# A change to a kernel

A Trainium2 kernel in raw Bass. Each change is traced through the code before it is run; then its result is given, and at the end why.

## The inputs

From the reference program:

~~~python
kernel_name = 'mk_gnn_preln_d2_gnn_r8_fe1c5e'
~~~

The reference program's inputs, by name, type and shape:

~~~text
x: float32 [6250, 128]
src: int32 [206250]
dst: int32 [206250]
edge_attr_128: float32 [206250, 128]
L0_gnn_W: float32 [128, 128]
L0_gnn_b: float32 [128]
L0_gnn_gamma: float32 [128]
L0_gnn_beta: float32 [128]
L1_gnn_u: float32 [64, 128]
L1_gnn_W1: float32 [384, 128]
L1_gnn_b1: float32 [128]
L1_gnn_W2: float32 [128, 128]
L1_gnn_b2: float32 [128]
L1_gnn_W3: float32 [128, 128]
L1_gnn_b3: float32 [128]
~~~

## The kernel

This version passes the check below. Parts that the changes do not touch are left out, as marked.

~~~python
from contextlib import ExitStack
import concourse.bass as bass
from concourse import mybir
F32 = mybir.dt.float32
F32R = mybir.dt.float32r
BF16 = mybir.dt.bfloat16
F16 = mybir.dt.float16
I32 = mybir.dt.int32
ALU = mybir.AluOpType
ACT = mybir.ActivationFunctionType
AX = mybir.AxisListType
P = 128
TILE = 128
GT = 4
W = 32
WT = 8
CG = 4
CT = CG * GT
WC = 96
DPI = 2
# ... lines 21 to 30 left out
def gnn_kernel(nc, x, src, dst, edge_attr, w_gcn, b_gcn, gamma, beta, u, w1, b1, w2, b2, w3, b3, out):
    N, D = x.shape
    E = src.shape[0]
    assert D == P and WT * CT == P
    NC = 512
    BC = NC // P
    NB = -(-N // P)
    CHUNKS = -(-NB // BC)
    FB = N // P
    TAILN = N - FB * P
    GE = GT * TILE
    FULL = E // GE
# ... lines 43 to 45 left out
    GG = STEPS * NG1
# ... lines 47 to 49 left out
    COUNTED = 6 * CG
    DS = -(-(FULL + 1) // COUNTED)
    NGP = max(NG, DS * COUNTED)
    QUADS = NGP // CG
# ... lines 54 to 62 stand in the diff
        return min(BC, NB - c * BC)
    table = nc.dram_tensor("scaled_h_table", (NB * P, P), F32, kind="Internal").ap()
    src_rows = src[0:FULL * GE].rearrange("(g e) -> g e", e=GE)
    dst_rows = dst[0:FULL * GE].rearrange("(g e) -> g e", e=GE)
# ... lines 67 to 73 left out
    with ExitStack() as ctx:
        def sb(name, shape, dt=F32, scope=ctx):
            return scope.enter_context(nc.sbuf_tensor(name, shape, dt))
        def bank(name, shape, scope):
            return scope.enter_context(nc.psum_tensor(name, shape, F32))
        def sem(name, scope):
            return scope.enter_context(nc.semaphore(name))
        def chained(v, steps):
            count = [0]
            def link(ins):
                count[0] += 1
                ins.then_inc(steps, 1)
                v.wait_ge(steps, count[0])
            return link
        dinv = sb("dinv", [P, NB])
        table_sb = sb("table_sb", [P, NB, 2, P], F32R)
        acc = sb("acc", [P, 2, AW])
        mean = sb("mean", [P, NB])
        var = sb("var", [P, NB])
        rstd = sb("rstd", [P, NB])
        shift = sb("shift", [P, NB])
# ... lines 95 to 111 left out
        ident = sb("ident", [P, P])
        ones_row = sb("ones_row", [1, P])
        ones_col = sb("ones_col", [P, 1], BF16)
        eps_col = sb("eps_col", [P, 1])
# ... lines 116 to 120 left out
        B_GCN, GAMMA, BETA, B1, B2, U = (cols[:, k:k + 1] for k in range(6))
        b1u = sb("b1u", [P, 1])
        bn = sb("bn", [P, 8])
        def layer_norm_stats(v, link, stats, var_ready, root_ready, norm_ready):
# ... lines 125 to 131 left out
            v.scalar_tensor_tensor(out=var[:], in0=rstd[:], scalar=1.0 / P, in1=shift[:],
                                   op0=ALU.mult, op1=ALU.add).then_inc(var_ready, 1)
            v.wait_ge(root_ready, 1)
            link(v.reciprocal(rstd[:], rstd[:]))
            v.scalar_tensor_tensor(out=shift[:], in0=mean[:], scalar=-1.0, in1=rstd[:],
# ... lines 137 to 145 stand in the diff
            raw_last = sb("raw_last", [1, GE], I32, scope)
            last_f = sb("last_f", [1, GE], scope=scope)
# ... lines 148 to 161 left out
            minus_start = sb("minus_start", [1, DCH], scope=scope)
            lo_int = sb("lo_int", [P, DG, GT], I32, scope)
# ... lines 164 to 173 stand in the diff
            ps_row = bank("ps_row", [P, 512], scope)
# ... lines 175 to 185 stand in the diff
                return min(P, FULL + 1 - c * P)
            turns = [("dst", c, True) for c in range(RC)] + [("dst", c, False) for c in range(RD, RC)]
            DST_TURNS = len(turns)
            turns += [("src", c, True) for c in range(RD + 1)] + [("src", c, False) for c in range(RD, RC)]
            def dense_part(c):
                first = max(0, GG - c * P)
                return first, c * P + first - GG
            with nc.Block() as block:
                @block.sync
                def _(sp):
                    last = FULL - (RC - 1) * P
# ... lines 197 to 202 left out
                    sp.dma_start(xs[:, 0:FB, :], x_full).then_inc(x_in, 16)
                    sp.wait_ge(zeroed, 1)
                    sp.dma_start(xs[0:TAILN, FB, :], x[FB * P:N, :]).then_inc(x_in, 16)
                    sp.dma_start(w_raw[:], w_gcn).then_inc(w_in, 16)
                    for k, vec in enumerate((b_gcn, gamma, beta, b1, b2)):
                        sp.dma_start(cols[:, k:k + 1], vec.rearrange("(p a) -> p a", a=1)).then_inc(w_in, 16)
                    sp.dma_start(U, u[0:1, :].rearrange("a p -> p a")).then_inc(w_in, 16)
                    sp.dma_start(w1_sb[:], w1.rearrange("(k p) n -> p k n", p=P)).then_inc(w_in, 16)
                    sp.dma_start(w2_sb[:], w2).then_inc(w_in, 16)
                    sp.dma_start(w3_sb[:], w3).then_inc(w_in, 16)
                    sp.dma_start(b3_row[:], b3.rearrange("(a n) -> a n", a=1)).then_inc(w_in, 16)
                    sp.wait_ge(dst_cast, 2)
                    sp.dma_start(edge_f[last:last + 1, RC - 1, :], last_f[:]).then_inc(last_put, 16)
                    load_rows(src_rows, src_in)
                    sp.dma_start(raw[last:last + 1, RC - 1, :], src_last).then_inc(src_in, 16)
# ... lines 218 to 220 left out
                def _(pool):
                    pool.memset(xs[:, FB:NB, :], 0.0).then_inc(zeroed, 1)
                    pool.memset(ident[:], 0.0).then_inc(consts, 1)
                    pool.wait_ge(consts, 1)
                    pool.affine_select(out=ident[:], in_=ident[:], compare_op=ALU.not_equal, fill=1.0, base=0,
                                       pattern=[[-1, P]], channel_multiplier=1).then_inc(ident_ok, 1)
                    for target, pattern in ((iota_c, [[1, WC]]), (iota_lo, [[1, P]]), (iota_key, [[1, KEYS]]),
                                            (nodes_row, [[0, CT], [1, WT]]), (wide_nodes_row, [[0, CG], [1, W]])):
                        pool.iota(target[:], pattern, base=0, channel_multiplier=0,
                                  allow_small_or_imprecise_dtypes=True).then_inc(consts, 1)
                    pool.memset(ones_row[:], 1.0).then_inc(consts, 1)
                    pool.memset(ones_col[:], 1.0).then_inc(consts, 1)
                    pool.wait_ge(consts, CONSTS)
                @block.vector
                def _(v):
# ... lines 236 to 281 left out
                    def save_dst(t):
                        _, c, grouped = turns[t]
                        v.wait_ge(turned, t + 1)
                        if grouped:
                            target, first = rel[:, c * P:c * P + rows(c), :], 0
                        else:
                            first, place = dense_part(c)
# ... lines 289 to 303 left out
                    for c in range(RD, RC):
                        v.wait_ge(rows_t, 4 + c - RD)
                        first, place = dense_part(c)
# ... lines 307 to 326 left out
                    v.tensor_scalar(starts[:, 0:STEPS, NG1:NGS],
                                    group_rows[:, 0, GG:NG].rearrange("a (s g) -> a s g", g=NG2), -float(W), None,
                                    ALU.add).then_inc(limits, 1)
# ... lines 330 to 342 left out
                    v.tensor_scalar(drel[:], drel[:], float(WT), None, ALU.add)
                    v.wait_ge(spread, 2 + SPREADS)
                    v.tensor_scalar(prel0[:], ps_small[:, 0:DCH], -float(WT), None, ALU.add)
# ... lines 346 to 380 stand in the diff
                def _(act):
                    act.wait_ge(src_in, 16 * (RC + 1))
# ... lines 383 to 387 left out
                    for t in range(DST_TURNS, len(turns)):
                        _, c, grouped = turns[t]
                        act.wait_ge(turned, t + 1)
                        if grouped:
                            n = min(P, GG - c * P)
                            first, target = 0, src_t[:, c * P:c * P + n, :]
                        else:
                            first, place = dense_part(c)
                            n = rows(c)
                            target = lo_int[:, place:place + n - first, :]
# ... lines 398 to 421 stand in the diff
                        _, c, grouped = turns[t]
                        if t >= 2:
# ... lines 424 to 475 left out
                    pe.wait_ge(w_in, 16 * W_LOADS)
                    pe.wait_ge(spread_read, -(-DT // 512) + 1)
                    pe.transpose(ps_small[:, 128:256], w_raw[:], ident[:]).then_inc(w_turned, 1)
# ... lines 479 to 500 stand in the diff
        passes = nc.snap(span // W + 1)
        chunk_passes = nc.snap(chunk_span // WC + 1)
        def group_hot(v, target, g, count, node_type_iota):
            offsets = rel[:, bass.ds(g, count), :].rearrange("p g t -> p (g t)")
            return v.tensor_tensor(target, offsets.unsqueeze(2).to_broadcast([P, count * GT, W]),
                                   node_type_iota.unsqueeze(1).to_broadcast([P, count * GT, W]), ALU.is_equal)
        with ExitStack() as scope:
# ... lines 508 to 510 left out
            block_hot = sb("block_hot", [P, 2, QS, NB], F16, scope)
            tally = sb("tally", [P, 2, QS], scope=scope)
            node_int = sb("node_int", [P, 2, QUADS], I32, scope)
            node_low = sb("node_low", [P, QUADS], scope=scope)
# ... lines 515 to 527 stand in the diff
                        for s in (hot_ready, counted, tallied, weighed, placed, deg_step):
                            v.sem_clear(s)
                        link = chained(v, deg_step)
                        v.tensor_scalar(rel[:], rel[:], -float(W), None, ALU.add)
                        link(v.tensor_scalar(window_node[:], window_node[:], float(W), None, ALU.add))
                        link(v.tensor_copy(node_int[:, 0, :], window_node[:]))
                        v.tensor_single_scalar(node_int[:, 1, :], node_int[:, 0, :], 7, ALU.logical_shift_right)
                        link(v.tensor_single_scalar(node_int[:, 0, :], node_int[:, 0, :], P - 1, ALU.bitwise_and))
                        v.tensor_copy(node_low[:], node_int[:, 0, :])
                        v.tensor_copy(node_block[:], node_int[:, 1, :])
                with nc.Block() as block:
                    @block.vector
                    def _(v):
                        def make_hot(s, b, reuse):
# ... lines 542 to 545 left out
                            v.tensor_tensor(hot[b][:].rearrange("p t g n -> p g t n"),
                                            offsets.unsqueeze(3).to_broadcast(whole),
                                            iota_c[:, 0:W].unsqueeze(1).unsqueeze(1).to_broadcast(whole),
                                            ALU.is_equal).then_inc(hot_ready, 1)
# ... lines 550 to 571 left out
                        for s in range((DS - 1) // 2 * 2, DS):
                            if s + 1 < DS:
                                make_hot(s + 1, (s + 1) % 2, True)
# ... lines 575 to 582 stand in the diff
                                pe.wait_ge(tallied, s - 1)
                            for k in range(QS):
                                for t in range(GT):
                                    ins = pe.matmul(ps_tally[b][:, k:k + 1], hot[b][:, t, k * CG:(k + 1) * CG, :].rearrange("p g n -> p (g n)"),
                                                    ones_col[:], start=(t == 0), stop=(t == GT - 1))
                            ins.then_inc(counted, 1)
                        def place(s, b, first=False, last=False):
                            pe.wait_ge(weighed, s + 1)
                            for k in range(QS):
# ... lines 592 to 616 stand in the diff
            deg_root, dinv_ok, h_back, row_ready, high_ready, low_ready = (
                sem(n, scope) for n in ("deg_root", "dinv_ok", "h_back", "row_ready", "high_ready",
                                        "low_ready"))
            row_out = [sem(f"row_out{k}", scope) for k in range(2)]
            with nc.Block() as block:
                @block.tensor
                def _(pe):
                    for c in range(CHUNKS):
                        if c >= 2:
                            pe.wait_ge(row_ready, c - 1)
                        for k in range(width(c)):
                            b = c * BC + k
                            ins = pe.transpose(ps_rows[c % 2][:, k, :], h_t[:, b * P:(b + 1) * P], ident[:])
                        ins.then_inc(h_back, 1)
                @block.scalar
                def _(act):
                    act.activation(dinv[:], dinv[:], ACT.Sqrt, bias=1.0).then_inc(deg_root, 1)
                    for c in range(CHUNKS):
                        n = width(c)
                        act.wait_ge(row_ready, c + 1)
                        act.copy(table_sb[:, c * BC:c * BC + n, 0, :], row_ring[:, c % 2, 0:n, :])\
                           .then_inc(high_ready, 1)
                @block.vector
                def _(v):
                    v.wait_ge(deg_root, 1)
                    v.reciprocal(dinv[:], dinv[:]).then_inc(dinv_ok, 1)
# ... lines 643 to 662 left out
                def _(sp):
                    for c in range(CHUNKS):
                        n = width(c)
                        sp.wait_ge(row_ready, c + 1)
                        sp.dma_start(table_blocks[:, c * BC:c * BC + n, :], row_ring[:, c % 2, 0:n, :])\
                          .then_inc(row_out[c % 2], 16)
                    for k in range(2):
                        sp.wait_ge(row_out[k], 16 * ((CHUNKS - k + 1) // 2))
# ... lines 671 to 673 left out
        ITEMS = PHASE * DPI
        NI = len(ITEMS)
# ... lines 676 to 680 left out
        CHNK = [j for j in range(NI) if ITEMS[j] == "c"]
# ... lines 682 to 685 left out
        def group_of(j, s):
            return s * NG1 + GATH.index(j) if j in GATH else GG + s * NG2 + DENSE.index(j)
        with ExitStack() as scope:
            counts_sb = [sb(f"counts_sb{k}", [P, NB, P], F32R, scope) for k in range(2)]
            lo_hot = sb("lo_hot", [P, HOTS, P], BF16, scope)
            key_hot = sb("key_hot", [P, HOTS, KEYS], BF16, scope)
            group_hots = sb("group_hots", [P, 2, GT, W], scope=scope)
            chunk_hot = sb("chunk_hot", [P, WC], scope=scope)
            product = sb("product", [P, 2, 2 * P], scope=scope)
            attr = sb("attr", [P, ATTRS, GT * P], scope=scope)
            gathered = sb("gathered", [P, GATHERS, GT, P], scope=scope)
            index = sb("index", [P, NG1, GT], I32, scope)
            ps_counts = [bank(f"ps_counts{k}", [P, 2, 512], scope) for k in range(2)]
            ps_product = [bank(f"ps_product{k}", [P, 512], scope) for k in range(2)]
            ps_sums = [bank(f"ps_sums{k}", [P, 512], scope) for k in range(2)]
            tile_moved, moved, hot_ready, built, saved, multiplied, product_ready, index_ready, gathers_open = (
                sem(n, scope) for n in ("tile_moved", "moved", "hot_ready", "built", "saved", "multiplied",
                                        "product_ready", "index_ready", "gathers_open"))
            attr_in = [sem(f"attr_in{k}", scope) for k in range(ATTRS)]
            gather_in = [sem(f"gather_in{k}", scope) for k in range(NG1)]
            item_hot = [sem(f"item_hot{j}", scope) for j in range(NI)]
            summed = [sem(f"summed{j}", scope) for j in range(NI)]
            added = [sem(f"added{j}", scope) for j in range(NI)]
            per_pass = (moved, hot_ready, built, saved, multiplied, product_ready, index_ready, gathers_open,
                        *attr_in, *gather_in, *item_hot, *summed, *added)
            def need(eng, semaphore, count):
                if not isinstance(count, int) or count > 0:
                    eng.wait_ge(semaphore, count)
            def nth(j, s):
                return s if ITEMS[j] == "c" else s + 1
            def before(j, k, s):
                if isinstance(s, int) and s == 0:
                    while j >= k and ITEMS[j - k] == "c":
                        k += k
                    return [(j - k, 1)] if j >= k else []
                i, t = (j - k, s) if j >= k else (j - k + NI, s - 1)
                return [(i, nth(i, t))]
            with nc.Block() as block:
                @block.gpsimd
                def _(pool):
                    pool.memset(acc[:, 0, :], 0.0)
                @block.vector
                def _(v):
                    v.memset(acc[:, 1, :], 0.0)
            with nc.Fori(0, passes):
                with nc.Block() as block:
                    @block.vector
                    def _(v):
                        v.sem_clear(tile_moved)
                        link = chained(v, tile_moved)
                        v.tensor_scalar(drel[:], drel[:], -float(WT), None, ALU.add)
# ... lines 737 to 749 left out
                with nc.Fori(0, chunk_passes):
                    with nc.Block() as block:
                        @block.vector
                        def _(v):
                            for s in per_pass:
                                v.sem_clear(s)
                            v.tensor_scalar(rel[:], rel[:], -float(W), None, ALU.add)
                            v.tensor_scalar(prel[:], prel[:], -float(WC), None, ALU.add)
                            v.tensor_scalar(starts[:, :, 0:NGS], starts[:, :, 0:NGS], float(W), None, ALU.add)
                            v.tensor_scalar(starts[:, 1:, NGS:NGS + DPI], starts[:, 1:, NGS:NGS + DPI], float(WC),
                                            None, ALU.add).then_inc(moved, 1)
                            v.wait_ge(moved, 1)
                            v.tensor_scalar(starts_int[:], starts[:], float(N), None, ALU.min)
                    with nc.Block() as block:
                        @block.sync
                        def _(sp):
                            def step(s):
# ... lines 767 to 782 left out
                        def _(pool):
                            def step(s):
                                for k in range(NG1):
                                    pool.wait_ge(index_ready, s * NG1 + k + 1)
                                    if k >= GATHERS:
                                        pool.wait_ge(summed[GATH[k - GATHERS]], s + 1)
                                    else:
                                        need(pool, summed[GATH[k - GATHERS]], s)
                                    pool.sem_inc(gathers_open, 1)
# ... lines 792 to 800 left out
                        def _(act):
                            def next_index(s, k):
                                need(act, gather_in[k], s * 16 * GT)
                                g = src_t[:, bass.ds(s * NG1 + k, 1), :].rearrange("p a t -> p (a t)")
                                act.copy(index[:, k, :], g).then_inc(index_ready, 1)
                            def save_product(s, phase):
                                need(act, multiplied, s * DPI + phase - 1)
                                need(act, summed[CHNK[phase]], s - 1)
                                act.copy(product[:, phase, :], ps_product[phase][:, 0:2 * P]).then_inc(product_ready, 1)
                            def step(s):
                                for pair in range(DPI * CT // 2):
                                    phase, q = divmod(2 * pair, CT)
                                    act.wait_ge(built, s * DPI * CT + 2 * pair + 2)
                                    if q == 0:
                                        need(act, multiplied, s * DPI + phase - 1)
                                    act.copy(
# ... lines 817 to 819 left out
                                    ).then_inc(saved, 1)
# ... lines 821 to 832 left out
                            for phase in range(DPI):
                                save_product(STEPS, phase)
                        @block.vector
                        def _(v):
                            regs = [v.alloc_register(f"start{k}") for k in range(NGS + DPI)]
                            def load_starts(s):
                                v.load(regs, starts_int[0:1, bass.ds(s, 1), 0:NGS + DPI].rearrange("a s g -> a (s g)"))
                            def chunk_item(s, j):
                                prev = prel[:, bass.ds(s * DPI + CHNK.index(j) - DPI, 1)]
                                v.tensor_scalar(chunk_hot[:], iota_c[:], prev, None, ALU.is_equal)\
                                 .then_inc(item_hot[j], 1)
                            def add_item(s, j, after):
                                for i, count in after:
                                    v.wait_ge(added[i], count)
                                v.wait_ge(summed[j], nth(j, s))
# ... lines 848 to 856 left out
                                v.tensor_tensor(win, win, new, ALU.add).then_inc(added[j], 1)
                            def step(s):
                                zero = isinstance(s, int) and s == 0
                                load_starts(s)
                                for q in range(DPI * CT):
# ... lines 862 to 866 left out
                                    v.tensor_scalar(key_hot[:, q % HOTS, :], iota_key[:],
                                                    key[:].rearrange("p g t -> p (g t)")[:, tile], None,
                                                    ALU.is_equal).then_inc(hot_ready, 1)
                                    if q in AT:
                                        j = AT.index(q)
                                        if not (zero and ITEMS[j] == "c"):
                                            for i, count in before(j, 2, s):
                                                v.wait_ge(summed[i], count)
# ... lines 875 to 888 left out
                            last = NI - 1
                            v.wait_ge(summed[last], STEPS)
# ... lines 891 to 895 left out
                        def _(pe):
                            def multiply(s, phase, blocks):
                                b = 1 - phase
                                if blocks[0] == 0:
                                    pe.wait_ge(saved, (s * DPI + phase) * (CT // 2))
                                    need(pe, product_ready, s * DPI + phase - 2)
                                for h in blocks:
                                    ins = pe.matmul(ps_product[b][:, 0:2 * P], counts_sb[b][:, h, :],
                                                    table_sb[:, h, :, :].rearrange("p a f -> p (a f)"),
                                                    start=(h == 0), stop=(h == NB - 1))
                                if blocks[-1] == NB - 1:
                                    ins.then_inc(multiplied, 1)
                            def sum_chunk(s, j):
                                phase = CHNK.index(j)
                                pe.wait_ge(product_ready, s * DPI + phase - 1)
                                pe.wait_ge(item_hot[j], nth(j, s))
                                for half in range(2):
                                    ins = pe.matmul(ps_sums[j % 2][:, 0:WC], product[:, phase, half * P:(half + 1) * P],
                                                    chunk_hot[:], start=(half == 0), stop=(half == 1))
                                ins.then_inc(summed[j], 1)
                            def sum_group(s, j):
                                e = ATTR.index(j)
                                ps = ps_sums[j % 2]
                                pe.wait_ge(item_hot[j], s + 1)
                                pe.wait_ge(attr_in[e % ATTRS], 16 * (s * (len(ATTR) // ATTRS) + e // ATTRS + 1))
                                for t in range(GT):
# ... lines 922 to 929 left out
                                ins.then_inc(summed[j], 1)
                            def step(s):
                                zero = isinstance(s, int) and s == 0
                                for q in range(DPI * CT):
                                    phase, slot = divmod(q, CT)
                                    if q % 2 == 0:
                                        need(pe, saved, s * (DPI * CT // 2) + q // 2 - 1)
                                    pe.wait_ge(hot_ready, s * DPI * CT + q + 1)
                                    pe.matmul(ps_counts[q // 2 % 2][:, q % 2, 0:KEYS], lo_hot[:, q % HOTS, :],
                                              key_hot[:, q % HOTS, :], start=True, stop=True).then_inc(built, 1)
                                    if slot in BLOCKS_AT and not (zero and phase == 0):
                                        multiply(s, phase, BLOCKS_AT[slot])
                                    if q in AT:
# ... lines 943 to 945 left out
                                        for i, count in before(j, 2, s):
                                            pe.wait_ge(added[i], count)
# ... lines 948 to 960 left out
        with ExitStack() as scope:
            def ring(name):
                return sb(name, [P, 2, NC], scope=scope)
            xs = sb("xs2", [P, NB, P], scope=scope)
# ... lines 965 to 968 left out
            ps_turn, ps_1, ps_2, ps_3 = ([bank(f"ps_{n}{k}", [P, NC], scope) for k in range(2)]
# ... lines 970 to 981 left out
            with nc.Block() as block:
                @block.sync
                def _(sp):
                    for c in range(CHUNKS - 1):
                        sp.dma_start(xs[:, c * BC:(c + 1) * BC, :], x_full[:, c * BC:(c + 1) * BC, :])\
                          .then_inc(x_in[c], 16)
                    sp.wait_ge(zeroed, 1)
                    sp.dma_start(xs[0:TAILN, FB, :], x[FB * P:N, :]).then_inc(x_in[CHUNKS - 1], 16)
                    for c in range(CHUNKS):
                        sp.wait_ge(y_ready, c + 1)
                        rows_of = y_ring[:, c % 2, :].rearrange("p (b f) -> p b f", b=BC)
                        if c < CHUNKS - 1:
                            sp.dma_start(out_full[:, c * BC:(c + 1) * BC, :], rows_of).then_inc(y_out[c % 2], 16)
                        else:
                            sp.dma_start(out[FB * P:N, :], rows_of[0:TAILN, 0, :]).then_inc(y_out[c % 2], 16)
                    for k in range(2):
                        sp.wait_ge(y_out[k], 16 * ((CHUNKS - k + 1) // 2))
                @block.gpsimd
                def _(pool):
                    pool.memset(xs[:, FB, :], 0.0).then_inc(zeroed, 1)
                    for c in range(CHUNKS):
                        n = width(c)
                        if c >= 2:
                            pool.wait_ge(conv_ready, c - 1)
                        parts = table_sb[:, c * BC:c * BC + n, :, :].bitcast(F32)
                        pool.tensor_tensor(slot(self_ring, c).rearrange("p (b f) -> p b f", b=n), parts[:, :, 0, :],
                                           parts[:, :, 1, :], ALU.add).then_inc(self_ready, 1)
                @block.vector
                def _(v):
# ... lines 1011 to 1044 left out
                def _(act):
                    for c in range(CHUNKS):
# ... lines 1047 to 1049 left out
                        for k in range(width(c)):
                            b = c * BC + k
                            part = slice(k * P, (k + 1) * P)
                            ins = act.activation(relu_ring[:, c % 2, part], conv_ring[:, c % 2, part], ACT.Relu,
                                                 scale=dinv[:, b:b + 1])
# ... lines 1055 to 1058 left out
                    for s in range(CHUNKS + 2):
                        if s < CHUNKS:
                            if s >= 2:
                                act.wait_ge(h2_turned, s - 1)
                            for k in range(width(s)):
                                n = s * BC + k
                                ins = act.activation(h2_ring[:, s % 2, k * P:(k + 1) * P], xs[:, n, :], ACT.Relu,
                                                     scale=rstd[:, n:n + 1], bias=shift[:, n:n + 1])
# ... lines 1067 to 1082 left out
                def _(pe):
# ... lines 1084 to 1149 left out
~~~

## The check

Each version is built for the chip and then run in the instruction-level simulator with its race detector on. The run must end, and the outputs must be finite and agree with the reference within bounds. A version can fail by a data race, a semaphore race, a deadlock, NaN or inf, wrong values, a read of memory that it has not written, or a refusal by the build. The simulator fills memory that was never written with NaN and refuses most reads of bytes that still belong to an earlier tile.

## Change 1, to the kernel above

~~~diff
--- before.py
+++ after.py
@@ -54,9 +54,8 @@
     RC = -(-NG // P)
     RD = GG // P
     AW = N + WC
-    BNC = 250
     KEYS = NB * WT
-    assert N % BNC == 0 and E % GE and FB == NB - 1 == (CHUNKS - 1) * BC and AW >= NB * P and NB <= P
+    assert E % GE and FB == NB - 1 == (CHUNKS - 1) * BC and AW >= NB * P and NB <= P
     assert 3 * RC * GE <= NB * P and RC * P <= 512 and KEYS <= 512
     assert NGS % ATTRS == 0 and NG1 % GATHERS == 0
     def width(c):
@@ -137,9 +136,14 @@
                                    op0=ALU.mult, op1=ALU.mult).then_inc(norm_ready, 1)
         early = ExitStack()
         h_t = sb("h_t", [P, NB * P], scope=early)
+        linear = ExitStack()
+        space = acc[:].rearrange("p a n -> p (a n)")
+        xs = space[:, 0:NB * P].rearrange("p (b f) -> p b f", f=P)
+        wg_t = sb("wg_t", [P, P], scope=linear)
+        h_ring = sb("h_ring", [P, 2, BC, P], scope=linear)
+        ht_ring = sb("ht_ring", [P, 2, NC], scope=linear)
+        sums = sb("sums", [P, 2, CHUNKS + 1], scope=linear)
         with ExitStack() as scope:
-            space = acc[:].rearrange("p a n -> p (a n)")
-            xs = space[:, 0:NB * P].rearrange("p (b f) -> p b f", f=P)
             raw, edge_f, unmasked = (space[:, NB * P + k * RC * GE:NB * P + (k + 1) * RC * GE]
                                      .rearrange("p (c e) -> p c e", c=RC) for k in range(3))
             raw = raw.bitcast(I32)
@@ -164,10 +168,6 @@
             hi_int = sb("hi_int", [P, DG, GT], I32, scope)
             stats = sb("stats", [P, NB, 6], scope=scope)
             w_raw = sb("w_raw", [P, P], scope=scope)
-            wg_t = sb("wg_t", [P, P], scope=scope)
-            h_ring = sb("h_ring", [P, 2, BC, P], scope=scope)
-            ht_ring = sb("ht_ring", [P, 2, NC], scope=scope)
-            bstats = sb("bstats", [P, N // BNC, 6], scope=scope)
             turn = [bank(f"turn{k}", [P, GT, P], scope) for k in range(2)]
             ps_turn = [bank(f"ps_turn{k}", [P, BC, P], scope) for k in range(2)]
             ps_lin = [bank(f"ps_lin{k}", [P, NC], scope) for k in range(2)]
@@ -175,11 +175,10 @@
             ps_small = bank("ps_small", [P, 512], scope)
             (x_in, dst_in, src_in, last_in, w_in, dst_cast, src_cast, last_put, zeroed, ident_ok, consts, turned,
              dst_read, src_read, limits, rows_t, spread, spread_read, dve_step, var_ok, root_ok, norm_ok,
-             h_ready, h_turned, ht_ready, lin_ready, lin_saved, w_turned, wg_ready, b1u_done, bvar_ok, broot_ok
-             ) = (sem(n, scope) for n in
+             w_turned, b1u_done) = (sem(n, scope) for n in
                   "x_in dst_in src_in last_in w_in dst_cast src_cast last_put zeroed ident_ok consts turned "
                   "dst_read src_read limits rows_t spread spread_read ln_step var_ok root_ok norm_ok "
-                  "h_ready h_turned ht_ready lin_ready lin_saved w_turned wg_ready b1u_done bvar_ok broot_ok".split())
+                  "w_turned b1u_done".split())
             W_LOADS = 11
             CONSTS = 8
             def rows(c):
@@ -346,35 +345,17 @@
                     v.tensor_scalar(window_node[:], ps_small[:, 256:256 + QUADS], -float(W), None, ALU.add)\
                      .then_inc(spread_read, 1)
                     v.wait_ge(w_turned, 1)
-                    v.tensor_copy(wg_t[:], ps_small[:, 128:256]).then_inc(wg_ready, 1)
+                    v.tensor_copy(wg_t[:], ps_small[:, 128:256])
                     v.wait_ge(x_in, 32)
                     for b in range(NB):
                         ins = v.bn_stats(stats[:, b, :], xs[:, b, :])
                     link(ins)
                     layer_norm_stats(v, link, stats, var_ok, root_ok, norm_ok)
-                    for c in range(CHUNKS):
-                        n = width(c)
-                        v.wait_ge(h_turned, c + 1)
-                        if c >= 2:
-                            v.wait_ge(lin_ready, c - 1)
-                        v.tensor_copy(ht_ring[:, c % 2, 0:n * P], ps_turn[c % 2][:, 0:n, :].rearrange(
-                            "p b n -> p (b n)")).then_inc(ht_ready, 1)
                     v.wait_ge(src_read, len(turns) - DST_TURNS)
                     link(v.tensor_single_scalar(hi_int[:], lo_int[:], 7, ALU.logical_shift_right))
                     link(v.tensor_single_scalar(lo_int[:], lo_int[:], P - 1, ALU.bitwise_and))
                     v.tensor_copy(src_lo[:], lo_int[:])
                     v.tensor_scalar(src_hi[:], hi_int[:], float(WT), None, ALU.mult)
-                    v.wait_ge(lin_saved, CHUNKS)
-                    for c in range(N // BNC):
-                        ins = v.bn_stats(bstats[:, c, :], h_t[:, c * BNC:(c + 1) * BNC])
-                    link(ins)
-                    v.bn_aggr(bn[:, 0:2], bstats[:].rearrange("p c s -> p (c s)")).then_inc(bvar_ok, 1)
-                    v.wait_ge(broot_ok, 1)
-                    link(v.reciprocal(bn[:, 3:4], bn[:, 2:3]))
-                    link(v.tensor_tensor(bn[:, 4:5], bn[:, 3:4], GAMMA, ALU.mult))
-                    link(v.tensor_tensor(bn[:, 5:6], bn[:, 0:1], bn[:, 4:5], ALU.mult))
-                    link(v.tensor_tensor(bn[:, 6:7], BETA, bn[:, 5:6], ALU.subtract))
-                    v.tensor_scalar(h_t[:], h_t[:], bn[:, 4:5], bn[:, 6:7], ALU.mult, ALU.add)
                     v.wait_ge(b1u_done, 1)
                     v.tensor_tensor(b1u[:], ps_small[:, 448:449], B1, ALU.add)
                 @block.scalar
@@ -398,24 +379,6 @@
                         act.copy(target.rearrange("p g t -> p t g"), turn[t % 2][:, :, first:n]).then_inc(src_read, 1)
                     act.wait_ge(var_ok, 1)
                     act.activation(rstd[:], var[:], ACT.Sqrt, bias=eps_col[:]).then_inc(root_ok, 1)
-                    act.wait_ge(norm_ok, 1)
-                    act.wait_ge(w_in, 16 * W_LOADS)
-                    for c in range(CHUNKS + 1):
-                        if c < CHUNKS:
-                            if c >= 2:
-                                act.wait_ge(h_turned, c - 1)
-                            for k in range(width(c)):
-                                n = c * BC + k
-                                ins = act.activation(h_ring[:, c % 2, k, :], xs[:, n, :], ACT.Relu,
-                                                     scale=rstd[:, n:n + 1], bias=shift[:, n:n + 1])
-                            ins.then_inc(h_ready, 1)
-                        if c >= 1:
-                            n = width(c - 1) * P
-                            act.wait_ge(lin_ready, c)
-                            act.activation(h_t[:, (c - 1) * NC:(c - 1) * NC + n], ps_lin[(c - 1) % 2][:, 0:n],
-                                           ACT.Identity, bias=B_GCN).then_inc(lin_saved, 1)
-                    act.wait_ge(bvar_ok, 1)
-                    act.activation(bn[:, 2:3], bn[:, 1:2], ACT.Sqrt, bias=eps_col[:]).then_inc(broot_ok, 1)
                 @block.tensor
                 def _(pe):
                     def turn_rows(t):
@@ -479,22 +442,6 @@
                     pe.wait_ge(src_cast, 1)
                     for t in range(DST_TURNS, len(turns)):
                         turn_rows(t)
-                    pe.wait_ge(wg_ready, 1)
-                    for c in range(CHUNKS + 1):
-                        if c < CHUNKS:
-                            pe.wait_ge(h_ready, c + 1)
-                            if c >= 2:
-                                pe.wait_ge(ht_ready, c - 1)
-                            for k in range(width(c)):
-                                ins = pe.transpose(ps_turn[c % 2][:, k, :], h_ring[:, c % 2, k, :], ident[:])
-                            ins.then_inc(h_turned, 1)
-                        if c >= 1:
-                            n = width(c - 1) * P
-                            pe.wait_ge(ht_ready, c)
-                            if c >= 3:
-                                pe.wait_ge(lin_saved, c - 2)
-                            pe.matmul(ps_lin[(c - 1) % 2][:, 0:n], wg_t[:], ht_ring[:, (c - 1) % 2, 0:n], start=True,
-                                      stop=True).then_inc(lin_ready, 1)
                     pe.matmul(ps_small[:, 448:449], w1_sb[:, 2, :], U, start=True, stop=True).then_inc(b1u_done, 1)
         span = nc.values_load(span_int[0:1, 0:1], min_val=0, max_val=N * (W // WT))
         chunk_span = nc.values_load(span_int[0:1, 1:2], min_val=0, max_val=N)
@@ -515,13 +462,17 @@
             node_block = sb("node_block", [P, QUADS], scope=scope)
             ps_tally = [bank(f"ps_tally{k}", [P, 512], scope) for k in range(2)]
             ps_degree = bank("ps_degree", [P, 512], scope)
+            ps_turn = [bank(f"ps_h{k}", [P, NC], scope) for k in range(2)]
+            ps_lin = [bank(f"ps_linear{k}", [P, NC], scope) for k in range(2)]
             hot_ready, counted, tallied, weighed, placed, deg_step = (
                 sem(f"deg_{n}", scope) for n in ("hot", "counted", "tallied", "weighed", "placed", "step"))
+            h_ready, h_turned, ht_ready, lin_ready, lin_saved, bn_step = (
+                sem(f"lin_{n}", scope) for n in ("h_ready", "h_turned", "ht_ready", "lin_ready", "saved", "step"))
             with nc.Block() as block:
                 @block.vector
                 def _(v):
                     v.memset(dinv[:], 0.0)
-            with nc.Fori(0, passes):
+            def degree_pass(with_linear):
                 with nc.Block() as block:
                     @block.vector
                     def _(v):
@@ -575,8 +526,60 @@
                             weigh(s, s % 2, True)
                         v.wait_ge(placed, DS)
                         v.tensor_tensor(dinv[:], dinv[:], ps_degree[:, 0:NB], ALU.add)
+                    if with_linear:
+                        @block.scalar
+                        def _(act):
+                            link = chained(act, bn_step)
+                            for c in range(CHUNKS + 2):
+                                if c < CHUNKS:
+                                    if c >= 2:
+                                        act.wait_ge(h_turned, c - 1)
+                                    for k in range(width(c)):
+                                        n = c * BC + k
+                                        ins = act.activation(h_ring[:, c % 2, k, :], xs[:, n, :], ACT.Relu,
+                                                             scale=rstd[:, n:n + 1], bias=shift[:, n:n + 1])
+                                    ins.then_inc(h_ready, 1)
+                                if 1 <= c <= CHUNKS:
+                                    n = width(c - 1) * P
+                                    act.wait_ge(h_turned, c)
+                                    if c >= 3:
+                                        act.wait_ge(lin_ready, c - 2)
+                                    act.copy(ht_ring[:, (c - 1) % 2, 0:n], ps_turn[(c - 1) % 2][:, 0:n])\
+                                       .then_inc(ht_ready, 1)
+                                if c >= 2:
+                                    k = c - 2
+                                    act.wait_ge(lin_ready, k + 1)
+                                    act.activation(h_t[:, k * NC:min(N, (k + 1) * NC)],
+                                                   ps_lin[k % 2][:, 0:min(N, (k + 1) * NC) - k * NC], ACT.Identity,
+                                                   bias=B_GCN, accum_out=sums[:, 0, k:k + 1]).then_inc(lin_saved, 1)
+                            act.wait_ge(lin_saved, CHUNKS)
+                            link(act.activation(sums[:, 0, 0:CHUNKS], sums[:, 0, 0:CHUNKS], ACT.Identity,
+                                                scale=-1.0 / N, accum_out=bn[:, 0:1]))
+                            act.wait_ge(lin_ready, CHUNKS)
+                            for k in range(CHUNKS):
+                                ins = act.activation(ht_ring[:, 0, 0:min(N, (k + 1) * NC) - k * NC],
+                                                     h_t[:, k * NC:min(N, (k + 1) * NC)], ACT.Square,
+                                                     bias=bn[:, 0:1], accum_out=sums[:, 1, k:k + 1])
+                                link(ins)
+                            act.activation(sums[:, 1, 0:CHUNKS], sums[:, 1, 0:CHUNKS], ACT.Identity,
+                                           scale=1.0 / N, accum_out=bn[:, 1:2])
                     @block.tensor
                     def _(pe):
+                        def turn_h(c):
+                            pe.wait_ge(h_ready, c + 1)
+                            if c >= 2:
+                                pe.wait_ge(ht_ready, c - 1)
+                            for k in range(width(c)):
+                                ins = pe.transpose(ps_turn[c % 2][:, k * P:(k + 1) * P], h_ring[:, c % 2, k, :],
+                                                   ident[:])
+                            ins.then_inc(h_turned, 1)
+                        def apply_linear(c):
+                            n = width(c) * P
+                            pe.wait_ge(ht_ready, c + 1)
+                            if c >= 2:
+                                pe.wait_ge(lin_saved, c - 1)
+                            pe.matmul(ps_lin[c % 2][:, 0:n], wg_t[:], ht_ring[:, c % 2, 0:n], start=True, stop=True)\
+                              .then_inc(lin_ready, 1)
                         def count(s, b, reuse):
                             pe.wait_ge(hot_ready, s + 1)
                             if reuse:
@@ -592,25 +595,56 @@
                                 ins = pe.matmul(ps_degree[:, 0:NB], low_hot[:, b, k, :], block_hot[:, b, k, :],
                                                 start=(first and k == 0), stop=(last and k == QS - 1))
                             ins.then_inc(placed, 1)
-                        count(0, 0, False)
-                        count(1, 1, False)
-                        place(0, 0, first=True)
-                        count(2, 0, True)
-                        place(1, 1)
-                        with pe.Fori(1, (DS - 1) // 2) as i:
-                            count(2 * i + 1, 1, True)
-                            place(2 * i, 0)
-                            count(2 * i + 2, 0, True)
-                            place(2 * i + 1, 1)
-                        for s in range((DS - 1) // 2 * 2, DS):
-                            if s + 1 < DS:
-                                count(s + 1, (s + 1) % 2, True)
-                            place(s, s % 2, last=(s == DS - 1))
+                        if with_linear:
+                            for s in range(max(DS, CHUNKS) + 1):
+                                if s < CHUNKS:
+                                    turn_h(s)
+                                if 1 <= s <= CHUNKS:
+                                    apply_linear(s - 1)
+                                if s < DS:
+                                    count(s, s % 2, s >= 2)
+                                if 1 <= s <= DS:
+                                    place(s - 1, (s - 1) % 2, first=(s == 1), last=(s == DS))
+                        else:
+                            count(0, 0, False)
+                            count(1, 1, False)
+                            place(0, 0, first=True)
+                            count(2, 0, True)
+                            place(1, 1)
+                            with pe.Fori(1, (DS - 1) // 2) as i:
+                                count(2 * i + 1, 1, True)
+                                place(2 * i, 0)
+                                count(2 * i + 2, 0, True)
+                                place(2 * i + 1, 1)
+                            for s in range((DS - 1) // 2 * 2, DS):
+                                if s + 1 < DS:
+                                    count(s + 1, (s + 1) % 2, True)
+                                place(s, s % 2, last=(s == DS - 1))
+            degree_pass(True)
+            with nc.Fori(1, passes):
+                degree_pass(False)
             with nc.Fori(0, passes):
                 with nc.Block() as block:
                     @block.vector
                     def _(v):
                         v.tensor_scalar(rel[:], rel[:], float(W), None, ALU.add)
+        with ExitStack() as scope:
+            broot_ok, bn_link = (sem(n, scope) for n in ("broot_ok", "bn_link"))
+            with nc.Block() as block:
+                @block.scalar
+                def _(act):
+                    act.activation(bn[:, 2:3], bn[:, 1:2], ACT.Sqrt, bias=eps_col[:]).then_inc(broot_ok, 1)
+                @block.vector
+                def _(v):
+                    link = chained(v, bn_link)
+                    v.memset(h_t[:, N:], 0.0)
+                    v.wait_ge(broot_ok, 1)
+                    link(v.reciprocal(bn[:, 3:4], bn[:, 2:3]))
+                    link(v.tensor_tensor(bn[:, 4:5], bn[:, 3:4], GAMMA, ALU.mult))
+                    link(v.tensor_tensor(bn[:, 5:6], bn[:, 0:1], bn[:, 4:5], ALU.mult))
+                    link(v.tensor_tensor(bn[:, 6:7], BETA, bn[:, 5:6], ALU.add))
+                    v.tensor_scalar(h_t[:, 0:N], h_t[:, 0:N], bn[:, 4:5], bn[:, 6:7], ALU.mult, ALU.add)
+        linear.close()
         with ExitStack() as scope:
             row_ring = sb("row_ring", [P, 2, BC, P], scope=scope)
             ps_rows = [bank(f"ps_rows{k}", [P, BC, P], scope) for k in range(2)]
~~~

### Trace

1. The diff, hunk by hunk.
 - The `BNC` constant and its assert term go.
 - `xs`, `wg_t`, `h_ring` and `ht_ring` move out of the first scope. The last three join a new `sums` in the stack `linear`; `bstats` goes.
 - Ten semaphores leave the first scope, `wg_ready` and `norm_ok`'s reader among what changes (`norm_ok` itself stays).
 - VectorE loses the `ht_ring` copies and the batch-norm; ScalarE loses relu, linear save and root; TensorE loses the transposes, the linear matmuls and `pe.wait_ge(wg_ready, 1)`.
 - The degree scope gains four banks, six semaphores and a function `degree_pass(with_linear)`. Its first call runs the linear work on ScalarE and TensorE.
 - A new block finishes the batch-norm, then `linear.close()`.

2. Is there PSUM room in the degree scope? `ps_tally` takes 2 banks, `ps_degree` 1, the new `ps_turn` 2 and `ps_lin` 2: 7 of 8 printed. `[P, NC]` fp32 is 2048 bytes, one bank. Lines 508 to 510 are left out. On the printed lines it fits.

3. SBUF: `wg_t` is 512 B, `h_ring` 4096 B, `ht_ring` 4096 B and `sums` 8·(CHUNKS+1) B. These were already live in the first scope beside `bstats`; the degree scope grows by under 9 KiB. The total cannot be formed from the printed lines. Nesting is proper: `early`, then `linear`, and `linear.close()` comes after the inner scopes end.

4. Does `xs` survive? It is the first NB·P columns of `acc` flattened; `raw`, `edge_f` and `unmasked` start at NB·P. `acc` is zeroed only in the later block with `pool.memset(acc[:, 0, :], 0.0)`. The degree scope's printed lines do not write `acc`, so the relu reads the same bytes.

5. Handshake of the new loop. ScalarE trip c=0: `h_ready`=1. TensorE s=0: `turn_h(0)` needs 1, gives `h_turned`=1, then `count(0)`. ScalarE c=1: relu 1 gives `h_ready`=2; copy 0 waits `h_turned`≥1, gives `ht_ready`=1. TensorE s=1: `turn_h(1)`, `apply_linear(0)` gives `lin_ready`=1, then `count(1)`, `place(0)`. ScalarE c=2: relu 2 waits `h_turned`≥1; copy 1 waits ≥2; save 0 waits `lin_ready`≥1.
 Middle trip s=5: `turn_h(5)` needs `h_ready`≥6 and `ht_ready`≥4 (copy 3, ScalarE trip 4). Trip 4's save 2 needs `lin_ready`≥3, which is `apply_linear(2)` at s=3. `apply_linear(4)` needs `ht_ready`≥5 and `lin_saved`≥3 (save 2, trip 4). No cycle.
 Last: c=CHUNKS+1 saves chunk CHUNKS−1 after `lin_ready`=CHUNKS, given at s=CHUNKS, and the TensorE range ends at max(DS, CHUNKS).

6. Slots. `h_ring[c % 2]` is refilled after `h_turned`≥c−1, that is chunk c−2 transposed. `ht_ring` slot of chunk c−1 is refilled after `lin_ready`≥c−2, chunk c−3 multiplied. `ps_turn` waits `ht_ready`≥c−1, `ps_lin` waits `lin_saved`≥c−1. Each names the previous user of the same slot.

7. Does the merged TensorE order upset the degree handshake? Old order: count 0, count 1, place 0, count 2, place 1. New order by trips: count 0; count 1, place 0; count 2, place 1; up to place(DS−1) at s=DS. The same sequence, with `reuse` from s=2 and the flags on first and last.

8. Batch-norm arithmetic. `sums[:, 0, k]` gets each chunk's sum over real columns, up to N. Scaling by −1/N and accumulating gives `bn[:, 0]` = −mean. Square with that bias gives (h−mean)², and 1/N makes it the population variance. Then `bn5` = −mean·scale and `ALU.add` with BETA gives BETA − mean·scale; the sign agrees.
 ScalarE waits its own `lin_saved`≥CHUNKS and links each Square; the scratch `ht_ring[:, 0]` is free after `lin_ready`≥CHUNKS. `sums` has no memset; the Trainium skill describes the accumulator output as the sum along the free dim and does not say that the old destination is added.
 `h_t[:, N:]`, no longer written by the save, gets `v.memset(h_t[:, N:], 0.0)` before the row transposes.

9. Moved reads across blocks: `rstd`, `shift`, `B_GCN` and `wg_t` are read in later blocks than their writers. TensorE waits `w_in` in the first block, so `B_GCN` and GAMMA have landed before it ends.
 `Fori(1, passes)` has zero trips when span < W; the first call is unconditional, so the count of passes is kept.

10. The removed waits in the first block. `pe.wait_ge(wg_ready, 1)` stood between the weight transpose and the last matmul. TensorE is now: `pe.transpose(ps_small[:, 128:256], w_raw[:], ident[:]).then_inc(w_turned, 1)`, `pe.wait_ge(src_cast, 1)`, the src `turn_rows`, then `pe.matmul(ps_small[:, 448:449], w1_sb[:, 2, :], U, ...)`. VectorE is: `v.wait_ge(w_turned, 1)`, then `v.tensor_copy(wg_t[:], ps_small[:, 128:256])`, now without an increment.
 `ps_small` is `[P, 512]` fp32, one 2 KiB bank on all 128 partitions. The copy reads bytes 512 to 1023 of it and the matmul writes bytes 1792 to 1795: same bank, same quadrants, different engines. The Trainium skill's PSUM page says any TensorE write with a VectorE read on one bank × quadrant collides, disjoint columns included, and must be semaphore-guarded by bank.

11. Does another chain order the pair? `spread_read` is incremented by VectorE before the copy, so it does not cover it. `src_cast` and `src_read` come from ScalarE, whose printed waits before them are `src_in` and `turned`, fed by SyncE and TensorE. ScalarE's `var_ok`, the first printed wait on VectorE work after the copy, stands behind the src turns and gates no TensorE instruction now. VectorE itself waits `src_read` only after the copy, the wrong direction. Previously `wg_ready`, and again `h_ready` through `norm_ok`, closed it. The body of `turn_rows` and lines 383 to 387 are left out.
 The src turns probably take longer than the copy, so the clash may not occur in time, but no printed increment orders it. The passing kernel waited for all `spread_read` increments before reusing this bank at other columns, which treats the bank as the unit.

12. After the matmul, the `b1u` read waits `b1u_done`; that side is guarded.

13. Weighing. The linear pipeline, slots and statistics hold up on the printed lines. The one fault found is the lost order between VectorE's `wg_t` copy and TensorE's write to column 448 of the same bank. It is an ordering fault, present whatever the data, and would be reported as a bank conflict in the first block. The doubt is whether the detector treats disjoint columns of one bank as a conflict when timing keeps them apart. The forecast is a data race.

Verdict before the run: it fails with a data race (chance of passing: 38 in 100).

### Result

The version failed with a data race.

~~~text
PsumBankConflict: PSUM bank conflict (core 0): PE WRITE(ps_small) and the earlier DVE READ(ps_small) both use PSUM bank 7, partitions 0-31, and nothing orders them: the earlier instruction is DVE instruction #79 and engine PE is only synchronized with DVE instructions through #78.
Prior Instruction I-214 : DVE TensorCopy wait:S[w_turned]>=1 out=[dt.float32@wg_t_set:[[128, 128], [1, 128]]] in=[dt.float32@ps_small_set+128:[[512, 128], [1, 128]]] 
Current Instruction I-428 :  PE Matmult out=[dt.float32@ps_small_set+448:[[512, 128], [1, 1]]] in=[dt.float32@cols_set+5:[[6, 128], [1, 1]], dt.float32@w1_sb_set+256:[[384, 128], [1, 128]]] start_tensor_calc=True stop_tensor_calc=True tile_size=(128, 128) tile_position=(0, 0)  update:S[b1u_done]++1
~~~

## Trying a fix

Steps 10 and 11 found it: DVE instruction #79 is the `wg_t` copy I-214, and Matmult I-428 writes column 448 of `ps_small` in bank 7 while PE is synchronized only through #78. The copy's completion must reach TensorE again before that matmul.

~~~diff
--- before.py
+++ after.py
@@ -176,8 +176,8 @@
             (x_in, dst_in, src_in, last_in, w_in, dst_cast, src_cast, last_put, zeroed, ident_ok, consts, turned,
              dst_read, src_read, limits, rows_t, spread, spread_read, dve_step, var_ok, root_ok, norm_ok,
-             w_turned, b1u_done) = (sem(n, scope) for n in
+             w_turned, wg_ready, b1u_done) = (sem(n, scope) for n in
                   "x_in dst_in src_in last_in w_in dst_cast src_cast last_put zeroed ident_ok consts turned "
                   "dst_read src_read limits rows_t spread spread_read ln_step var_ok root_ok norm_ok "
-                  "w_turned b1u_done".split())
+                  "w_turned wg_ready b1u_done".split())
             W_LOADS = 11
             CONSTS = 8
@@ -346,5 +346,5 @@
                      .then_inc(spread_read, 1)
                     v.wait_ge(w_turned, 1)
-                    v.tensor_copy(wg_t[:], ps_small[:, 128:256])
+                    v.tensor_copy(wg_t[:], ps_small[:, 128:256]).then_inc(wg_ready, 1)
                     v.wait_ge(x_in, 32)
                     for b in range(NB):
@@ -443,4 +443,5 @@
                     for t in range(DST_TURNS, len(turns)):
                         turn_rows(t)
+                    pe.wait_ge(wg_ready, 1)
                     pe.matmul(ps_small[:, 448:449], w1_sb[:, 2, :], U, start=True, stop=True).then_inc(b1u_done, 1)
         span = nc.values_load(span_int[0:1, 0:1], min_val=0, max_val=N * (W // WT))
~~~

The copy raises `wg_ready` to 1 on completion, so the matmul can touch the bank only afterwards. The copy needs `w_turned`, which TensorE gives before this wait, so no cycle forms; `b1u_done` guards the later read. One semaphore comes back, below the ten removed. The remaining doubt is what the early stop hid: `Fori(1, passes)` with no trips, the accumulator outputs and SBUF room. The printed handshakes recount cleanly, so a pass is likelier. Chance of passing: 80 in 100.

The patched version gave wrong values.

~~~text
output 0 (6250, 128): relative error 7.578e-01 (under 2e-2 is asked for); farthest at (4338, 13): -0.4375048875808716 for 8.592734336853027
~~~

### A second try, on top of the first

The first fault is gone: the `ps_small` conflict no longer shows, and wrong values it hid now do. The message names only an output element, so the place is inferred. Recounted, the linear handshakes, the signs of the batch-norm and its ranges up to N = 6250 agree with the removed code. What remains is `nc.Fori(1, passes)`. With span below W, `passes` is 1 and this loop must make no trip; no printed loop over `passes` had that need before. Likely the body runs once anyway. `rel` then falls by 2W, while `nc.Fori(0, passes)` gives back one W, so the later group windows no longer match their edges. A repair can give both loops one count that never asks for zero trips. One more window past the span adds zero degree.

~~~diff
--- before.py
+++ after.py
@@ -448,4 +448,5 @@
         chunk_span = nc.values_load(span_int[0:1, 1:2], min_val=0, max_val=N)
         passes = nc.snap(span // W + 1)
+        degree_passes = nc.snap(span // W + 2)
         chunk_passes = nc.snap(chunk_span // WC + 1)
         def group_hot(v, target, g, count, node_type_iota):
@@ -623,7 +624,7 @@
                                 place(s, s % 2, last=(s == DS - 1))
             degree_pass(True)
-            with nc.Fori(1, passes):
+            with nc.Fori(1, degree_passes):
                 degree_pass(False)
-            with nc.Fori(0, passes):
+            with nc.Fori(0, degree_passes):
                 with nc.Block() as block:
                     @block.vector
~~~

With `passes` at 1 the degree loop makes one trip, `rel` falls by 2W and gets 2W back; larger counts balance too. The extra window lies past every real offset, so `dinv` gains nothing, provided padded edges never match, which a left-out line decides. The cause is inferred: if an empty loop already worked, the wrong values stay, and the accumulator outputs, which might carry over between instructions, would be next. One more register value is held. Chance of passing: 62 in 100.

The patched version passed the check.

The second run bears out the loop count: only the loop bounds changed, and the values agree. It does not show the empty loop's behaviour directly, nor that `passes` was 1 for the drawn inputs, and the patched version was not run on a chip. The patch cures both faults and keeps the linear work beside the degree pass. It adds one degree window, run past the span. That padded edges never match there was a guess at left-out lines. Against "the ten removed": eight semaphores were removed.

## Why change 1 failed

The PSUM page of the Trainium skill gives the rule for the first fault: two engines must be ordered per bank × quadrant, whatever the columns. In the passing kernel `pe.wait_ge(wg_ready, 1)` protected the pair, and so did the chain `norm_ok`, `h_ready`.

The second fault is one of counting: whatever the degree passes take from `rel` must be given back the same number of times. Before the change both degree loops had the bounds 0 and `passes`, which is at least 1, so neither was ever empty. Peeling the first pass off made an empty loop possible, and the runs fit a body that is still executed once.

On a chip an overlap would raise `PSUM_COLLISION` and can corrupt the copied weights; hardware does not arbitrate. The turns in between make overlap a matter of timing, not run.

The trace in hindsight. Steps 10 and 11 decided the first failure. Step 1 is false in "Ten semaphores leave the first scope": eight leave (`h_ready`, `h_turned`, `ht_ready`, `lin_ready`, `lin_saved`, `wg_ready`, `bvar_ok`, `broot_ok`). Step 3 is false in "These were already live" as far as it covers `sums`, which is new; the other three were live.

Step 9 took "zero trips" for granted and concluded that "the count of passes is kept"; the runs speak against it, since mending that count alone brought the right values. Step 13's "The one fault found" was therefore not the only one in the version, though the linear pipeline and statistics it cleared did hold.

Step 11's "all `spread_read` increments" and its search for a chain rest partly on left-out lines; the message confirms there is none. The first result settles step 13's doubt: disjoint columns of one bank are reported when unordered.

To carry over. When work is moved out of a block, list each wait that goes with it and look for accesses left behind that relied on it, treating two engines' accesses to one PSUM bank and quadrant as a pair to order even at disjoint columns. When a first pass is peeled off a runtime loop, do not assume that the rest may be empty: check what the loop does with a count of zero.
